# A change to a kernel

A Trainium2 kernel in raw Bass. Each change is traced through the code before it is run; then its result is given, and at the end why.

## The inputs

The reference program's inputs, by name, type and shape:

~~~text
x: float32 [16, 112, 256]
ctx_1024: float32 [16, 375, 256]
condB_tau: float32 [16]
fside_BxS2_0: float32 [16, 375]
L0_xcond_Wq: float32 [256, 256]
L0_xcond_bq: float32 [256]
L0_xcond_Wk: float32 [256, 256]
L0_xcond_bk: float32 [256]
L0_xcond_Wv: float32 [256, 256]
L0_xcond_bv: float32 [256]
L0_xcond_Wo: float32 [256, 256]
L0_xcond_bo: float32 [256]
L0_ffn_router_w: float32 [64, 256]
L0_ffn_e_bias: float32 [64]
L0_ffn_Wg: float32 [64, 256, 128]
L0_ffn_Wu: float32 [64, 256, 128]
L0_ffn_Wd: float32 [64, 128, 256]
L0_ffn_SWg: float32 [256, 256]
L0_ffn_SWu: float32 [256, 256]
L0_ffn_SWd: float32 [256, 256]
L1_xcond_Wq: float32 [256, 256]
L1_xcond_bq: float32 [256]
L1_xcond_Wk: float32 [256, 256]
L1_xcond_bk: float32 [256]
L1_xcond_Wv: float32 [256, 256]
L1_xcond_bv: float32 [256]
L1_xcond_Wo: float32 [256, 256]
L1_xcond_bo: float32 [256]
L1_ffn_Wg: float32 [8, 256]
L1_ffn_W1: float32 [8, 704, 256]
L1_ffn_W2: float32 [8, 256, 704]
L1_ffn_W3: float32 [8, 704, 256]
~~~

## The kernel

This version passes the check below. Parts that the changes do not touch are left out, as marked.

~~~python
from contextlib import ExitStack
import numpy as np
import concourse.bass as bass
import concourse.mybir as mybir
F32 = mybir.dt.float32
I32 = mybir.dt.int32
ALU = mybir.AluOpType
ACT = mybir.ActivationFunctionType
AX = mybir.AxisListType
P = 128
B, Q, S, D = 16, 112, 375, 256
KD = D // P
NH, DH = 16, 16
HPC = P // DH
ST, SP_ = 3, 125
TB = Q * B
EPS = 1e-5
# ... lines 18 to 33 stand in the diff
C_MH = 386
C_E = 387
C_END = 387 + 64
def constants():
    c = np.zeros((P, C_END), np.float32)
# ... lines 39 to 45 left out
    c[:, C_R0:C_R0 + L0.E] = np.arange(L0.E) * L0.region + P + 1
    c[:, C_R1:C_R1 + L1.E] = np.arange(L1.E) * L1.region + P + 1
# ... lines 48 to 50 left out
def build(nc, a, out, stop=None):
    ctx = ExitStack()
    def sb(name, shape, dt=F32):
        return ctx.enter_context(nc.sbuf_tensor(name, shape, dt))
    sems = {}
    def sem(name):
        if name not in sems:
            sems[name] = ctx.enter_context(nc.semaphore(name))
        return sems[name]
    with ctx:
        bank = [ctx.enter_context(nc.psum_tensor(f"bank{i}", [P, 512], F32)) for i in range(8)]
        con = sb("con", [P, C_END])
        ident = con[:, C_ID:C_ID + P]
        ones = sb("ones", [Q, P])
        resid = sb("resid", [Q, B, D])
# ... lines 66 to 74 left out
        tau = sb("tau", [P, B])
# ... lines 76 to 87 left out
        xnTall = kept[:, 0:KD * TB].rearrange("p (k t) -> p k t", k=KD)
# ... lines 89 to 93 left out
        eti = sb("eti", [P, 2], I32)
        wq = [sb(f"wq{l}", [P, KD, D]) for l in range(2)]
        wk = [sb(f"wk{l}", [P, KD, D]) for l in range(2)]
        wv = [sb(f"wv{l}", [P, KD, D]) for l in range(2)]
        wo = [sb(f"wo{l}", [P, KD, D]) for l in range(2)]
        bqk = [sb(f"bqk{l}", [P, 2, KD]) for l in range(2)]
        bvo = [sb(f"bvo{l}", [Q, 2, D]) for l in range(2)]
        rw = [sb(f"rw{l}", [P, KD, L.E]) for l, L in enumerate(LAYERS)]
        ebias = sb("ebias", [Q, L0.E])
        swu = sb("swu", [P, 2, KD, D])
        swd = sb("swd", [P, KD, D])
        EM = L0.E
# ... lines 106 to 124 left out
        keys = [sb(f"keys{l}", [Q, B, L.E]) for l, L in enumerate(LAYERS)]
        p8 = sb("p8", [Q, 8])
        idx = sb("idx", [Q, 2, 8], I32)
        eq = sb("eq", [Q, 8, EM])
        w8 = [sb(f"w8{l}", [Q, B, L.K]) for l, L in enumerate(LAYERS)]
        cnt = sb("cnt", [P, EM])
        ntile = sb("ntile", [P, EM])
# ... lines 132 to 138 left out
        et2 = sb("et2", [P, 2])
        ex2 = sb("ex2", [P, 2])
        use2 = sb("use2", [P, 2])
        act = sb("act", [P, EM])
        arank = sb("arank", [P, EM])
# ... lines 144 to 151 stand in the diff
        zrow = sb("zrow", [P, D])
        xb = sb("xb", [P, 4, D])
        xT = sb("xT", [P, 2, KD, P])
        sgate = sb("sgate", [P, 2, 448 * 2])
        hh = sb("hh", [P, 2, 448 * 2])
        hT = sb("hT", [P, 2, 6 * P])
        yb = sb("yb", [P, 4, D])
        ringbuf = sb("ringbuf", [P, max(L.ring * L.cols for L in LAYERS)])
# ... lines 160 to 166 stand in the diff
            if not (isinstance(value, int) and value <= 0):
                eng.wait_ge(s, value)
        def hold(eng):
            eng.sem_inc(s_held["dve" if eng is nc.vector else "pool"], 1)
# ... lines 171 to 177 stand in the diff
        s_sc, s_ttr, s_exp, s_t, s_pv = sem("scores_mm"), sem("scores_shifted"), sem("exp_done"), sem("probs_T"), sem("pv_mm")
        s_tev = sem("probsT_ev")
        s_oev = sem("attn_out_ev")
        s_var, s_rstd = [sem("var_q"), sem("var_x")], [sem("rstd_q"), sem("rstd_x")]
        s_veps = [sem("veps_q"), sem("veps_x")]
        s_xn, s_xn2, s_idx = sem("xn_done"), sem("xn2_done"), sem("slots_done")
        s_lgx, s_pl, s_sel = sem("logit_exp"), sem("probs_l1"), sem("chosen")
        s_scat = [sem(f"scattered{u}") for u in range(2)]
        s_free = sem("scatter_buffers_free")
        s_xall = sem("xnT_kept")
        s_dv = sem("dve_chain")
        s_gat = [sem(f"gathered{u}") for u in range(2)]
        s_cmb = sem("combined")
        s_route = sem("route_tables")
        s_tabo, s_tabi = sem("table_out"), sem("table_in")
        s_yi = sem("yidx_copied")
        s_zero = sem("zeros_written")
        s_wl = [[sem(f"w{l}_in{s}") for s in range(L.ring)] for l, L in enumerate(LAYERS)]
        s_wr = sem("experts_ready")
        s_xl = [sem(f"xtile_in{u}") for u in range(4)]
        s_yst = [sem(f"ytile_out{u}") for u in range(4)]
        s_txt, s_txe, s_gu, s_sil, s_h, s_ht, s_hte, s_dn, s_ye = (sem(x) for x in (
            "xtile_T", "xtile_T_ev", "gate_up_mm", "silu_done", "h_done", "h_T", "h_T_ev", "down_mm", "y_ev"))
        s_sgu, s_ssil, s_sh, s_sdn, s_sev = (sem(x) for x in ("sh_up_mm", "sh_silu", "sh_h", "sh_down_mm", "sh_ev"))
# ... lines 202 to 208 stand in the diff
        ROW = {"XT": 1, "Q": 1, "K0": 1, "K1": 1, "V01": 1, "V2": 1, "OT": -1, "O2T": -1, "OP": -1, "XT2": -1, "LG": -1, "RK": -2}
        BANK_JOBS = (("Q", "OT", "OP", "K0", "S15", "V01"), ("XT", "V2", "RK", "O2T", "K1", "XT2", "LG"))
        AHEAD_S, AHEAD_X, AHEAD_E = 3, 2, 1
        def score_bank(h):
            return h % 3 if h < NH - 1 else 6
        def in_layer(b, offset):
            return not isinstance(b, int) or 0 <= b + offset < B
        def bodies(eng, L, body, first, last):
            base = B * L.number
# ... lines 218 to 222 left out
                body(i * 2 + (base + 3), i * 2 + 3, 1)
            body(base + B - 2, B - 2, 0)
            body(base + B - 1, B - 1, 1)
            last()
# ... lines 227 to 255 stand in the diff
                    wait(sp, mm["V01"], n + 1)
                    wait(sp, s_dl, n + 1)
                    load_ctx(b + 2, u)
                with sp.Fori(0, (B - 2) // 2) as i:
                    step(i * 2 + base, i * 2, 0)
                    step(i * 2 + (base + 1), i * 2 + 1, 1)
            def tile_loads(L):
                l = L.number
# ... lines 264 to 266 left out
                sp.dma_start(tab_d[l].rearrange("k (c p) -> p k c", p=P), tabc[:, :, :], allow_slow_non_contiguous=True).then_inc(s_tabo, 16)
                sp.wait_ge(s_tabo, 16 * (l + 1))
                sp.dma_start(tabr[:, :, :], tab_d[l].rearrange("(o k) t -> o k t", o=1)).then_inc(s_tabi, 16)
                sp.wait_ge(s_tabi, 16 * (l + 1))
                sp.wait_ge(s_zero, 16 * 4)
                t0 = sum(M.tiles for M in LAYERS[:l])
                def load(t, u):
                    r = sp.value_load(tabr[0:1, 0, bass.ds(t, 1)], min_val=0, max_val=L.E * L.region)
                    need = sp.value_load(tabr[0:1, 2, bass.ds(t, 1)], min_val=1, max_val=L.E)
                    sp.wait_ge(s_wr, need + (L0.E if l else 0))
                    sp.dma_start(xb[:, u, :], xs_d[l][bass.ds(r, P), :]).then_inc(s_xl[u], 16)
                if l:
                    sp.wait_ge(s_txt, t0)
                for u in range(4):
                    load(u, u)
                with sp.Fori(0, L.tiles // 4 - 1) as i:
                    for u in range(4):
                        sp.wait_ge(s_txt, i * 4 + (t0 + u + 1))
                        load(i * 4 + (4 + u), u)
            def scat_count(l, n):
                return 16 * (L0.K * (n if l == 0 else B // 2) + (L1.K * n if l else 0))
            stream_ctx(L0)
            if stop == "attn0":
                sp.wait_ge(ev["RK"], B)
                sp.dma_start(out.rearrange("b q d -> q b d"), resid[:, :, :]).then_inc(s_out[0], 16)
                sp.wait_ge(s_out[0], 16)
                return
            tile_loads(L0)
# ... lines 295 to 298 left out
            stream_ctx(L1)
            if stop == "attn1":
                sp.wait_ge(ev["RK"], 2 * B)
                sp.dma_start(out.rearrange("b q d -> q b d"), resid[:, :, :]).then_inc(s_out[0], 16)
                sp.wait_ge(s_out[0], 16)
                return
            tile_loads(L1)
            def store(b, u, n):
                sp.wait_ge(s_cmb, n)
                sp.dma_start(out[bass.ds(b, 1)].rearrange("o q d -> (o q) d"), fin[:, u, :]).then_inc(s_out[u], 16)
# ... lines 309 to 314 left out
        def _(pe):
            M0, M1 = bank[6], bank[7]
            pe.wait_ge(s_con, 32)
# ... lines 318 to 326 left out
            def attention(L):
                l = L.number
                base = B * l
                def job(j, n, u, prev):
# ... lines 331 to 339 left out
                    elif j == "OP":
                        pe.wait_ge(ev["O2T"], n + 1)
                        last = project(M0[0:Q, 0:D], lambda k: o2T[:, k, :], lambda k: wo[l][:, k, :])
                    elif j == "XT":
# ... lines 344 to 349 stand in the diff
                    elif j in ("K0", "K1"):
                        m = int(j[1])
                        pe.wait_ge(s_ctx[u], ctx_count(n, u))
                        last = project((M0, M1)[m][:, 0:S], lambda k: wk[l][:, k, m * P:(m + 1) * P], lambda k: ctxT[:, u, k, :])
                    elif j in ("V01", "V2"):
                        dst = M0 if j == "V01" else M1
                        pe.wait_ge(s_ctx[u], ctx_count(n, u))
                        for t in ((0, 1) if j == "V01" else (2,)):
                            last = project(dst[0:SP_, t % 2 * D:(t % 2 + 1) * D], lambda k: ctxT[:, u, k, t * SP_:(t + 1) * SP_], lambda k: wv[l][:, k, :])
# ... lines 359 to 361 left out
                    elif j == "LG":
                        pe.wait_ge(ev["XT2"], n + 1)
                        last = project(M1[0:Q, 0:L.E], lambda k: xn2T[:, k, :], lambda k: rw[l][:, k, :])
                    elif j == "RK":
                        pe.wait_ge(s_sel, n + 1)
                        pe.matmul(M1[0:Q, 0:L.E], con[0:Q, C_TRI:C_TRI + Q], sel[:, 0:L.E], start=True, stop=True)
# ... lines 368 to 388 left out
                def pv(n, u, h):
# ... lines 390 to 392 left out
                        pe.wait_ge(ev["V2"], n + 1)
                        wait(pe, s_oev, n)
                    for t in range(ST):
                        last = pe.matmul(bank[5][32 * (h % 4):32 * (h % 4) + DH, h // 4 * Q:(h // 4 + 1) * Q], vv[:, u, t, h * DH:(h + 1) * DH],
# ... lines 397 to 403 stand in the diff
                    for j, prev in (("K0", []), ("K1", []), ("XT", [(ev["K1"], n + 1)]), ("V2", [(ev["XT"], n + 1)]), ("V01", [(ev["K0"], n + 1)]),
                                    ("Q", [(ev["V01"], n + 1)])):
# ... lines 406 to 411 stand in the diff
                        free = [[(ev["Q"], n + 1)], [(ev["V2"], n + 1)]]
                    elif not in_layer(b, -2):
                        free[1] = [(ev["K1"], n + 1)]
                    for h in range(NH):
# ... lines 416 to 434 left out
                def last():
# ... lines 436 to 440 left out
                    job("O2T", n, 1, [(ev["RK"], n)])
                    job("OP", n, 1, [(ev["OT"], n + 1)])
                    job("XT2", n, 1, [(ev["O2T"], n + 1)])
                    job("LG", n, 1, [(ev["XT2"], n + 1)])
# ... lines 445 to 450 stand in the diff
                    for m in range(KD):
                        pe.wait_ge(s_sh, i * 2 + (m + SH_CREDIT - 1))
                        for j in range(2):
                            last = project(bank[2 * m + j][:, 0:4 * Q], lambda k: swu[:, j, k, m * P:(m + 1) * P], lambda k: xnTall[:, k, bass.ds(i * (4 * Q), 4 * Q)])
                        last.then_inc(s_sgu, 1)
                    for r in range(4):
# ... lines 457 to 459 left out
                        project(bank[4 + r % 2][0:Q, 0:D], lambda k: hh[:, k, r * Q:(r + 1) * Q], lambda k: swd[:, k, :]).then_inc(s_sdn, 1)
            def experts(L):
                l = L.number
                t0 = sum(M.tiles for M in LAYERS[:l])
                pe.wait_ge(s_tabi, 16 * (l + 1))
# ... lines 465 to 474 left out
                def column(tl):
                    return pe.value_load(tabr[0:1, 1, bass.ds(tl, 1)], min_val=0, max_val=(L.ring - 1) * L.cols)
                def gate_up(t, u, col):
# ... lines 478 to 481 left out
                    if l == 0:
                        for k in range(KD):
                            last = pe.matmul(bank[u % 2][:, 0:2 * L.I], xT[:, u % 2, k, :], wcol[:, bass.ds(col + k * 2 * L.I, 2 * L.I)], start=(k == 0), stop=(k == KD - 1))
                        last.then_inc(s_gu, 1)
                    else:
                        half = L.I // 2
                        for c in range(2):
                            pe.wait_ge(s_h, (t - t0) * 2 + (L0.tiles - 1 + c))
                            for j in range(2):
                                for k in range(KD):
                                    last = pe.matmul(bank[2 * c + j][:, 0:half], xT[:, u % 2, k, :], wcol[:, bass.ds(col + (j * KD + k) * L.I + c * half, half)],
                                                     start=(k == 0), stop=(k == KD - 1))
                            last.then_inc(s_gu, 1)
                def h_T(t, u):
# ... lines 496 to 499 left out
                    else:
                        pe.wait_ge(s_h, (t - t0) * 2 + (L0.tiles + 2))
                        wait(pe, s_hte, t)
                        for c, w in enumerate(L.chunks):
                            last = pe.transpose(bank[5 + c // 4][0:w, c % 4 * P:(c % 4 + 1) * P], hh[:, 0, c * P:c * P + w], ident)
                        last.then_inc(s_ht, 1)
                def down(t, u, col):
                    pe.wait_ge(s_hte, t + 1)
                    wait(pe, s_ye, t - 1 if l == 0 else t)
                    wcol = ringbuf
                    y = bank[6 + u % 2] if l == 0 else bank[7]
                    for c, w in enumerate(L.chunks):
                        last = pe.matmul(y[:, 0:D], hT[0:w, u % 2, c * P:(c + 1) * P], wcol[0:w, bass.ds(col + 2 * L.up + c * D, D)],
                                         start=(c == 0), stop=(c == len(L.chunks) - 1))
                    last.then_inc(s_dn, 1)
# ... lines 515 to 524 stand in the diff
                    nxt = column(tl + 2) if ahead2 else None
                    if l == 0:
                        if ahead2:
                            xt(t + 2, (u + 2) % 4)
                        if behind:
                            down(t - 1, (u - 1) % 4, cols[-1])
                        h_T(t, u)
                    return {-1: cols[0], 0: cols.get(1), 1: nxt}
                xt(t0, 0)
                if l == 0:
                    xt(t0 + 1, 1)
                cols = {0: column(0), 1: column(1)}
                gate_up(t0, 0, cols[0])
                for u in range(4):
                    cols = body(t0 + u, u, u, cols, True, True, u > 0)
                with pe.Fori(0, n // 4 - 2) as i:
                    cols = {k: column(i * 4 + (4 + k)) for k in (-1, 0, 1)}
                    for u in range(4):
                        cols = body(i * 4 + (t0 + 4 + u), i * 4 + (4 + u), u, cols, True, True, True)
                cols = {k: column(n - 4 + k) for k in (-1, 0, 1)}
                for u in range(4):
                    cols = body(t0 + n - 4 + u, n - 4 + u, u, cols, u < 3, u < 2, True)
                down(t0 + n - 1, 3, cols[-1])
            pe.sem_inc(s_dn, 1)
            pe.sem_inc(s_sdn, SDN_CREDIT)
            attention(L0)
# ... lines 551 to 554 left out
            experts(L0)
            attention(L1)
# ... lines 557 to 559 left out
            experts(L1)
        @block.vector
        def _(dve):
            chain = {"base": 0, "n": 0}
            SPAN = 112
            def link(ins):
                chain["n"] += 1
                ins.then_inc(s_dv, 1)
                dve.wait_ge(s_dv, chain["base"] + chain["n"])
            def close():
                assert chain["n"] <= SPAN, chain["n"]
                if chain["n"] < SPAN:
                    dve.sem_inc(s_dv, SPAN - chain["n"])
# ... lines 573 to 579 left out
            dve.sem_inc(s_sh, SH_CREDIT)
            dve.sem_inc(s_sev, SEV_CREDIT)
            dve.wait_ge(s_con, 32)
            dve.wait_ge(s_x, 16)
            dve.tensor_scalar(taun[:, :], tau[:, :], -0.25, None, ALU.mult).then_inc(s_taun, 1)
            dve.wait_ge(s_taun, 1)
            def moments(j, src):
# ... lines 587 to 589 left out
                dve.sem_inc(s_var[j], 1)
            def norm(j, n, dst, src, signal):
                dve.wait_ge(s_rstd[j], n + 1)
                link(dve.tensor_scalar(dst, src, mv[:, j, 0:1], rstd[:, j:j + 1], ALU.subtract, ALU.mult))
                dve.sem_inc(signal, 1)
            def combine(m, b, u, count, final, part=0, parts=1):
                K = LAYERS[m].K
                if part == 0:
                    dve.wait_ge(s_gat[u], count)
                for k in range(K * part // parts, K * (part + 1) // parts):
                    dst = at(resid, b)
                    if final and k == K - 1:
                        wait(dve, s_out[u], (b - u) * 8)
                        dst = fin[:, u, :]
                    link(dve.scalar_tensor_tensor(dst, yg[:, u, k, :], at(w8[m], b)[:, k:k + 1], at(resid, b), ALU.mult, ALU.add))
                if part == parts - 1:
                    dve.sem_inc(s_cmb, 1)
            def attention(L):
                l, E, K = L.number, L.E, L.K
# ... lines 609 to 616 left out
                def job(j, n, b, u):
                    if j in mm:
                        dve.wait_ge(mm[j], n + 1)
                    if j == "OT":
# ... lines 621 to 623 left out
                        link(dve.tensor_tensor(o2[:, :], o2[:, :], bvo[l][:, 0, :], ALU.add))
                    elif j == "OP":
                        link(dve.tensor_tensor(at(resid, b), at(resid, b), bvo[l][:, 1, :], ALU.add))
                        link(dve.tensor_tensor(at(resid, b), bank[6][0:Q, 0:D], at(resid, b), ALU.add))
                        dve.sem_inc(ev[j], 1)
                        moments(1, at(resid, b))
                        return
                    elif j == "LN2":
                        wait(dve, s_free, n - 1 + FREE_CREDIT)
                        norm(1, n, xn2[:, u, :], at(resid, b), s_xn2)
                        return
                    elif j == "Q":
                        wait(dve, s_qblk, n)
                        for m in range(KD):
                            link(dve.tensor_scalar(qT[:, m, :], bank[6][:, m * Q:(m + 1) * Q], bqk[l][:, 0, m:m + 1], taun[:, bass.ds(b, 1)], ALU.add, ALU.mult))
# ... lines 639 to 642 left out
                    elif j == "SLOT":
# ... lines 644 to 648 left out
                        dve.sem_inc(s_idx, 1)
                        return
                    elif j == "W8":
                        link(dve.tensor_tensor(eq[:, 0:K, 0:E], key[:, 0:E].unsqueeze(1).to_broadcast([Q, K, E]), p8[:, 0:K].unsqueeze(2).to_broadcast([Q, K, E]), ALU.is_equal))
                        link(dve.tensor_tensor(eq[:, 0:K, 0:E], eq[:, 0:K, 0:E], coef[:, 0:E].unsqueeze(1).to_broadcast([Q, K, E]), ALU.mult))
                        link(dve.tensor_reduce(at(w8[l], b), eq[:, 0:K, 0:E], AX.X, ALU.add))
                        return
                    dve.sem_inc(ev[j], 1)
                def top_of_8(values, count):
# ... lines 658 to 661 left out
                    link(dve.tensor_tensor(cmpb[:, :, :], cmpb[:, :, :], con[0:Q, C_LT:C_LT + 64].rearrange("p (j i) -> p j i", j=8), ALU.mult))
# ... lines 663 to 665 left out
                def route(part, n):
                    if l == 0 and part == 0:
# ... lines 668 to 670 left out
                        link(dve.tensor_tensor(sfc[:, :], sc[:, :], ebias[:, :], ALU.add))
# ... lines 672 to 678 left out
                    elif l == 0 and part == 2:
# ... lines 680 to 686 left out
                        dve.sem_inc(s_sel, 1)
# ... lines 688 to 693 left out
                    elif part == 0:
# ... lines 695 to 697 left out
                        dve.sem_inc(ev["LG"], 1)
                        dve.sem_inc(s_pl, 1)
# ... lines 700 to 704 left out
                    elif part == 2:
                        top_of_8(sc[:, 0:E], K)
                        link(dve.tensor_copy(sel[:, 0:E], keep8[:, :]))
                        dve.sem_inc(s_sel, 1)
# ... lines 709 to 721 left out
                def extra(j, n, b, u):
                    if j[0] == "R" and j[1].isdigit():
                        route(int(j[1]), n)
                    elif j[0] == "C":
                        combine(0, b, u, (b - u) * (8 * L0.K) + 16 * L0.K, False, int(j[1]), 4)
                    elif j == "MOM":
                        moments(0, at(resid, b))
                    elif j == "LN1":
                        wait(dve, mm["XT"], n)
                        norm(0, n, xn[:, :], at(resid, b), s_xn)
                    else:
                        job(j, n, b, u)
# ... lines 734 to 740 stand in the diff
                        if l:
                            for part in range(4):
                                extra(f"C{part}", n, b, b)
                        extra("MOM", n, b, b)
                        extra("LN1", n, b, b)
                        if b == 0:
# ... lines 747 to 752 stand in the diff
                    for h in range(NH):
                        if h < NH - AHEAD_X:
                            ttr(n, u, h + AHEAD_X, n * NH + (h + AHEAD_X))
                        elif in_layer(b, 1):
# ... lines 757 to 771 left out
            def tables(L):
                l, E, K, R = L.number, L.E, L.K, float(L.region)
                start(SP_TAB[l])
                c = C_R1 if l else C_R0
                link(dve.tensor_tensor(cnt[:, 0:E], run[:, 0:E], con[:, c:c + E], ALU.subtract))
                def whole(t):
                    link(dve.tensor_scalar(t, t, 12582912.0, None, ALU.add))
# ... lines 779 to 784 stand in the diff
                while step < E:
                    link(dve.tensor_copy(dst[:, 0:step], src[:, 0:step]))
                    link(dve.tensor_tensor(dst[:, step:E], src[:, step:E], src[:, 0:E - step], ALU.add))
                    src, dst, step = dst, src, step * 2
# ... lines 789 to 793 left out
                total, last_active = cumt[:, E - 1:E], arank[:, E - 1:E]
                for j in range(2):
                    link(dve.tensor_scalar(le[:, 0:E], cumt[:, 0:E], con[:, C_T + j:C_T + j + 1], None, ALU.is_le))
# ... lines 797 to 799 left out
                    link(dve.scalar_tensor_tensor(lt2[:, 0:E], con[:, C_E:C_E + E], et[:, j:j + 1], back[:, 0:E], ALU.is_equal, ALU.mult))
                    link(dve.tensor_reduce(ex2[:, j:j + 1], lt2[:, 0:E], AX.X, ALU.add))
                link(dve.tensor_scalar(use2[:, :], et[:, :], E - 0.5, None, ALU.is_lt))
                link(dve.scalar_tensor_tensor(ex2[:, :], con[:, C_T:C_T + 2], float(P), ex2[:, :], ALU.mult, ALU.subtract))
                link(dve.tensor_scalar(ex2[:, :], ex2[:, :], -E * R, None, ALU.add))
                link(dve.tensor_tensor(ex2[:, :], ex2[:, :], use2[:, :], ALU.mult))
                link(dve.tensor_scalar(tabc[:, 0, :], ex2[:, :], E * R, None, ALU.add))
                link(dve.tensor_scalar(fix[:, 0:1], last_active, -1.0, None, ALU.add))
                link(dve.tensor_scalar(et2[:, :], et2[:, :], fix[:, 0:1], None, ALU.min))
                link(dve.tensor_scalar(tabc[:, 2, :], et2[:, :], 1.0, None, ALU.add))
# ... lines 810 to 815 stand in the diff
                link(dve.tensor_reduce(load2[:, 0:1], lt2[:, 0:E], AX.X, ALU.add))
                link(dve.tensor_tensor(lt2[:, 0:E], le[:, 0:E], cumt[:, 0:E], ALU.mult))
                link(dve.tensor_reduce(load2[:, 1:2], lt2[:, 0:E], AX.X, ALU.add))
                link(dve.tensor_scalar(fix[:, 0:1], total, -1.0, float(L.tiles), ALU.mult, ALU.add))
                link(dve.tensor_tensor(fix[:, 1:2], load2[:, 1:2], total, ALU.is_equal))
                link(dve.scalar_tensor_tensor(load2[:, 1:2], fix[:, 1:2], fix[:, 0:1], load2[:, 1:2], ALU.mult, ALU.add))
                link(dve.tensor_scalar(load2[:, 1:2], load2[:, 1:2], 1.0, None, ALU.add))
                link(dve.tensor_copy(tabc[:, 3, :], load2[:, :]))
                dve.sem_inc(s_route, 1)
                close()
            def output_rows(L, b):
                l, E = L.number, L.E
# ... lines 828 to 832 left out
            def shared():
                with dve.Fori(0, 4) as i:
# ... lines 835 to 841 left out
                    for r in range(4):
                        output_rows(L0, i * 4 + r)
                        dve.wait_ge(s_sdn, i * 4 + (r + 1 + SDN_CREDIT))
                        link(dve.tensor_tensor(at(resid, i * 4 + r), bank[4 + r % 2][0:Q, 0:D], at(resid, i * 4 + r), ALU.add))
                        dve.sem_inc(s_sev, 1)
                    close()
                dve.sem_inc(s_route, 1)
            def experts(L):
                l = L.number
                t0 = sum(M.tiles for M in LAYERS[:l])
                def xT_ev(t, u):
# ... lines 853 to 855 left out
                    else:
                        wait(dve, s_gu, (t - t0) * 2 + (GU_END - 2))
                    src = bank[2 + u % 2] if l == 0 else bank[4]
                    dve.tensor_copy(xT[:, u % 2, :, :].rearrange("p k t -> p (k t)"), src[:, 0:D]).then_inc(s_txe, 1)
                def h(t, u):
                    if l == 0:
                        dve.wait_ge(s_sil, t + 1)
                        wait(dve, s_ht, t - 1)
                        dve.tensor_tensor(hh[:, u % 2, 0:L.I], sgate[:, u % 2, 0:L.I], bank[u % 2][:, L.I:2 * L.I], ALU.mult).then_inc(s_h, 1)
                    else:
                        half = L.I // 2
                        for c in range(2):
                            dve.wait_ge(s_sil, (t - t0) * 2 + (GU_END + c + 1))
                            dve.wait_ge(s_ht, t)
                            dve.tensor_tensor(hh[:, 0, c * half:(c + 1) * half], sgate[:, 0, c * half:(c + 1) * half], bank[2 * c + 1][:, 0:half], ALU.mult).then_inc(s_h, 1)
                def hT_ev(t, u):
                    dve.wait_ge(s_ht, t + 1)
                    dve.wait_ge(s_dn, t)
# ... lines 874 to 876 left out
                n = L.tiles
                if l == 0:
                    xT_ev(t0, 0)
                    xT_ev(t0 + 1, 1)
                    h(t0, 0)
# ... lines 882 to 886 left out
                    for u in range(4):
                        body(t0 + u, u, True, True)
                    with dve.Fori(0, n // 4 - 2) as i:
                        for u in range(4):
                            body(i * 4 + (t0 + 4 + u), u, True, True)
                    for u in range(4):
                        body(t0 + n - 4 + u, u, u < 3, u < 2)
                else:
                    xT_ev(t0, 0)
# ... lines 896 to 900 left out
                    for u in range(4):
                        body(t0 + u, u, True)
                        start(SP_ROWS + u)
                        for b in range(4 * u, 4 * u + 4):
                            output_rows(L1, b)
                        close()
                    dve.sem_inc(s_route, 1)
                    with dve.Fori(0, n // 4 - 2) as i:
                        for u in range(4):
                            body(i * 4 + (t0 + 4 + u), u, True)
                    for u in range(4):
                        body(t0 + n - 4 + u, u, u < 3)
            GU_END = L0.tiles
            attention(L0)
            if stop == "attn0":
                return
            tables(L0)
            shared()
            experts(L0)
            attention(L1)
            if stop == "attn1":
                return
            tables(L1)
            experts(L1)
            def final(b, u):
                start(b + SP_FIN)
                combine(1, b, u, (b - u) * (8 * L1.K) + (16 * L1.K + 8 * L0.K * B), True)
# ... lines 928 to 934 left out
        def _(act):
            def attention(L):
                l = L.number
# ... lines 938 to 949 left out
                def job(j, n, u):
# ... lines 951 to 963 left out
                    elif j in ("K0", "K1"):
                        m = int(j[1])
                        act.activation(kT[:, u, m, :], bank[6 + m][:, 0:S], ACT.Identity, bias=bqk[l][:, 1, m:m + 1]).then_inc(ev[j], 1)
                    elif j == "LG":
                        act.activation(sg[:, 0:L.E], bank[7][0:Q, 0:L.E], ACT.Exp, scale=-1.0).then_inc(s_lgx, 1)
                        act.wait_ge(s_lgx, n + 1)
                        act.sem_inc(ev[j], 1)
                    elif j == "V01":
                        act.activation(vv[:, u, 0:2, :].rearrange("p t d -> p (t d)"), bank[6][0:SP_, :], ACT.Copy).then_inc(ev[j], 1)
                    elif j == "V2":
# ... lines 974 to 980 stand in the diff
                        exp(0, h, base * NH + h)
                def body(n, b, u):
                    for h in range(NH):
                        g = n * NH + h
# ... lines 985 to 1014 left out
            def experts(L):
                l = L.number
                t0 = sum(M.tiles for M in LAYERS[:l])
                n = L.tiles
                def silu(t, u):
                    if l == 0:
                        act.wait_ge(s_gu, t + 1)
                        wait(act, s_h, t - 1)
                        act.activation(sgate[:, u % 2, 0:L.I], bank[u % 2][:, 0:L.I], ACT.Silu).then_inc(s_sil, 1)
                    else:
                        half = L.I // 2
                        for c in range(2):
                            act.wait_ge(s_gu, (t - t0) * 2 + (L0.tiles + c + 1))
                            act.wait_ge(s_h, (t - t0) * 2 + (L0.tiles - 1 + c))
                            act.activation(sgate[:, 0, c * half:(c + 1) * half], bank[2 * c][:, 0:half], ACT.Silu).then_inc(s_sil, 1)
                def hT_ev(t, u):
                    act.wait_ge(s_ht, t + 1)
                    wait(act, s_dn, t)
                    act.activation(hT[:, u % 2, 0:P], bank[4 + u % 2][:, 0:P], ACT.Copy).then_inc(s_hte, 1)
                def y_ev(t, tl, u):
                    act.wait_ge(s_dn, t + 2)
# ... lines 1036 to 1039 left out
                    act.dma_start(y_d[l][bass.ds(tl * P, P), :], yb[:, u, :]).then_inc(s_yst[u], 16)
                if l == 0:
                    silu(t0, 0)
                def body(t, tl, u, ahead, behind):
                    if l == 0:
                        if ahead:
                            silu(t + 1, (u + 1) % 4)
                        if behind:
                            y_ev(t - 1, tl - 1, (u - 1) % 4)
                        hT_ev(t, u)
                    else:
                        silu(t, u)
                        if behind:
                            y_ev(t - 1, tl - 1, (u - 1) % 4)
                for u in range(4):
                    body(t0 + u, u, u, True, u > 0)
                with act.Fori(0, n // 4 - 2) as i:
                    for u in range(4):
                        body(i * 4 + (t0 + 4 + u), i * 4 + (4 + u), u, True, True)
                for u in range(4):
                    body(t0 + n - 4 + u, n - 4 + u, u, u < 3, True)
                y_ev(t0 + n - 1, n - 1, 3)
            act.wait_ge(s_con, 32)
            attention(L0)
# ... lines 1064 to 1066 left out
            experts(L0)
            attention(L1)
            if stop == "attn1":
                return
            experts(L1)
        @block.gpsimd
        def _(pool):
            pool.sem_inc(s_free, FREE_CREDIT)
            pool.sem_inc(s_xall, 1)
            pool.wait_ge(s_con, 32)
# ... lines 1077 to 1081 left out
            def spread_q(n, u):
                pool.wait_ge(ev["Q"], n + 1)
                wait(pool, s_sc, (n - 1) * NH)
                for m in range(KD):
                    last = pool.tensor_tensor(qblk[:, u, m, :, :], qT[:, m:m + 1, :].to_broadcast([P, HPC, Q]),
                                              con[:, C_HEAD:C_HEAD + HPC].unsqueeze(2).to_broadcast([P, HPC, Q]), ALU.mult)
                last.then_inc(s_qblk, 1)
            def keep_xnT(n, b):
                pool.wait_ge(ev["XT2"], n + 1)
                pool.tensor_copy(xnTall[:, :, bass.ds(b * Q, Q)], xn2T[:, :, :]).then_inc(s_xall, 1)
            def deviation(j, n):
# ... lines 1093 to 1096 left out
                pool.tensor_tensor(rstd[:, j:j + 1], veps[:, j:j + 1], con[0:Q, C_MH:C_MH + 1], ALU.pow).then_inc(s_rstd[j], 1)
            def scatter(L, n, u, part):
                pool.wait_ge(s_idx, n + 1)
                hold(pool)
                for k in range(L.K * part // 4, L.K * (part + 1) // 4):
                    pool.indirect_dma_start(xs_d[L.number], bass.IndirectOffsetOnAxis(ap=idx[:, u, k:k + 1], axis=0), xn2[:, u, :], None).then_inc(s_scat[u], 16)
            def gather(m, b, u, copies):
# ... lines 1104 to 1107 left out
                for k in range(LAYERS[m].K):
                    pool.indirect_dma_start(yg[:, u, k, :], None, y_d[m], bass.IndirectOffsetOnAxis(ap=yidx[:, u, k:k + 1], axis=0)).then_inc(s_gat[u], 16)
            def attention(L):
                l = L.number
                base = B * l
                def landed(b, u):
                    pool.wait_ge(s_scat[u], (b - u) * (8 * L.K) + 16 * (L.K + (L0.K * B // 2 if l else 0)))
                    pool.sem_inc(s_free, 1)
                def first():
                    delta(base, 0)
# ... lines 1118 to 1123 stand in the diff
                def body(n, b, u):
                    def part(p):
                        if in_layer(b, -2):
                            scatter(L, n - 2, u, p)
                    if in_layer(b, 1):
# ... lines 1129 to 1152 left out
                    landed(B - 2, 0)
                    for p in range(4):
                        scatter(L, n, 1, p)
                    landed(B - 1, 1)
                bodies(pool, L, body, first, last)
# ... lines 1158 to 1184 stand in the diff
            attention(L0)
            if stop == "attn0":
                return
            experts(L0)
            attention(L1)
            if stop == "attn1":
                return
            experts(L1)
# ... lines 1193 to 1199 left out
def layout(i):
    i = {k: np.asarray(v) for k, v in i.items()}
    a = {"con": constants(), "x": np.ascontiguousarray(i["x"].transpose(1, 0, 2)), "tau": i["condB_tau"], "delta": i["fside_BxS2_0"]}
    a["ctxT"] = np.ascontiguousarray(i["ctx_1024"].transpose(0, 2, 1).reshape(B, KD, P, S).transpose(0, 2, 1, 3).reshape(B, P, KD * S))
    for l in range(2):
        for n in "qkvo":
            a[f"w{n}{l}"] = chunks_first(i[f"L{l}_xcond_W{n}"].T)
        a[f"bqk{l}"] = np.ascontiguousarray(np.stack([i[f"L{l}_xcond_b{n}"].reshape(KD, P).T for n in "qk"], 1))
        a[f"bv{l}"], a[f"bo{l}"] = i[f"L{l}_xcond_bv"], i[f"L{l}_xcond_bo"]
    a["rw0"] = chunks_first(i["L0_ffn_router_w"].T)
    a["rw1"] = chunks_first(i["L1_ffn_Wg"].T)
    a["ebias"] = i["L0_ffn_e_bias"]
    a["swu"] = np.ascontiguousarray(np.stack([chunks_first(i["L0_ffn_SWg"]), chunks_first(i["L0_ffn_SWu"])], 1))
    a["swd"] = chunks_first(i["L0_ffn_SWd"])
    gu = np.stack([i["L0_ffn_Wg"], i["L0_ffn_Wu"]], 2).reshape(L0.E, KD, P, 2 * L0.I).transpose(0, 2, 1, 3).reshape(L0.E, P, -1)
    a["we0"] = np.ascontiguousarray(np.concatenate([gu, i["L0_ffn_Wd"]], 2))
    up = [i[f"L1_ffn_{n}"].transpose(0, 2, 1).reshape(L1.E, KD, P, L1.I).transpose(0, 2, 1, 3).reshape(L1.E, P, -1) for n in ("W1", "W3")]
    pad = len(L1.chunks) * P - L1.I
    down = np.pad(i["L1_ffn_W2"].transpose(0, 2, 1), ((0, 0), (0, pad), (0, 0))).reshape(L1.E, -1, P, D).transpose(0, 2, 1, 3).reshape(L1.E, P, -1)
    a["we1"] = np.ascontiguousarray(np.concatenate(up + [down], 2))
    return a
def kernel(**inputs):
# ... lines 1222 to 1225 left out
    aps = {n[3:]: nc.dram_tensor(n, v.shape, mybir.dt.from_np(v.dtype), kind="ExternalInput").ap() for n, v in arrays.items()}
    out = nc.dram_tensor("out", (B, Q, D), F32, kind="ExternalOutput").ap()
# ... lines 1228 to 1230 left out
~~~

## The check

Each version is built for the chip and then run in the instruction-level simulator with its race detector on. The run must end, and the outputs must be finite and agree with the reference within bounds. A version can fail by a data race, a semaphore race, a deadlock, NaN or inf, wrong values, a read of memory that it has not written, or a refusal by the build. The simulator fills memory that was never written with NaN and refuses most reads of bytes that still belong to an earlier tile. The race detector takes semaphore waits and drains, with what follows from them, as order. Queue order serves between TensorE's matmuls and transposes, except in the row-tile case below; on another engine it does not order a compute instruction's write after an earlier compute instruction's read, whatever the distance. It also counts as data races, when nothing orders them, two engines on one PSUM bank and 32-partition quadrant, reads included; two matmuls from different row tiles of one tiling mode into one bank and quadrant; and two Pool instructions in which different Q7 cores both read or both write the same 16 partitions, the cores being counted from each operand's start partition. A wait on an engine's compute instruction covers its earlier compute instructions. Most reads of SBUF or PSUM bytes last written under another tensor's name are refused, padding included.

## Change 1, to the kernel above

~~~diff
--- before.py
+++ after.py
@@ -18,16 +18,16 @@
 NX = 4
 BIG = 3.0e38
 class Layer:
-    def __init__(self, number, experts, chosen, inner, ring, unroll):
-        self.number, self.E, self.K, self.I, self.ring, self.unroll = number, experts, chosen, inner, ring, unroll
+    def __init__(self, number, experts, chosen, inner, ring, unroll, all_used):
+        self.number, self.E, self.K, self.I, self.ring, self.unroll, self.all_used = number, experts, chosen, inner, ring, unroll, all_used
         self.chunks = [min(P, inner - c) for c in range(0, inner, P)]
         self.region = P + TB
-        tiles = (TB * chosen + experts * (P - 1)) // P
+        tiles = (TB * chosen + experts * (P if all_used else P - 1)) // P
         self.tiles = -(-tiles // unroll) * unroll
         self.up = KD * inner
         self.cols = 2 * self.up + len(self.chunks) * D
-L0 = Layer(0, 64, 8, 128, 8, 4)
-L1 = Layer(1, 8, 2, 704, 2, 4)
+L0 = Layer(0, 64, 8, 128, 8, 4, False)
+L1 = Layer(1, 8, 2, 704, 2, 4, True)
 LAYERS = (L0, L1)
 TT = 256
 C_ID, C_TRI, C_HEAD, C_LT, C_T, C_R0, C_R1 = 0, 128, 240, 248, 312, 314, 378
@@ -144,8 +144,8 @@
         cumt = sb("cumt", [P, EM])
         load2 = sb("load2", [P, 2])
         fix = sb("fix", [P, 2])
-        tabc = sb("tabc", [P, 4, 2], I32)
-        tabr = sb("tabr", [1, 4, TT], I32)
+        tabc = sb("tabc", [P, 5, 2], I32)
+        tabr = sb("tabr", [1, 5, TT], I32)
         yidx_all = sb("yidx_all", [Q, B, 8], I32)
         yidx = sb("yidx", [Q, 2, 8], I32)
         fin = sb("fin", [Q, 2, D])
@@ -160,7 +160,7 @@
         ring = [ringbuf[:, 0:L.ring * L.cols].rearrange("p (r c) -> p r c", r=L.ring) for L in LAYERS]
         xs_d = [nc.dram_tensor(f"xs_d{l}", [L.E * L.region + P, D], F32, kind="Internal").ap() for l, L in enumerate(LAYERS)]
         y_d = [nc.dram_tensor(f"y_d{l}", [L.tiles * P, D], F32, kind="Internal").ap() for l, L in enumerate(LAYERS)]
-        tab_d = [nc.dram_tensor(f"tab_d{l}", [4, TT], I32, kind="Internal").ap() for l in range(2)]
+        tab_d = [nc.dram_tensor(f"tab_d{l}", [5, TT], I32, kind="Internal").ap() for l in range(2)]
         def at(t, i):
             return t[:, bass.ds(i, 1), :].rearrange("p o f -> p (o f)")
         def wait(eng, s, value):
@@ -171,7 +171,9 @@
         JOBS = ("OT", "O2T", "OP", "XT", "Q", "XT2", "K0", "LG", "K1", "V01", "V2", "RK")
         mm = {j: sem(j + "_mm") for j in JOBS}
         ev = {j: sem(j + "_ev") for j in JOBS}
-        s_con, s_wts, s_x = sem("constants_in"), sem("weights_in"), sem("x_in")
+        s_con, s_x = sem("constants_in"), sem("first_x_in")
+        s_wkv, s_wq, s_wts = ([sem(f"{n}{l}_in") for l in range(2)] for n in ("wkv", "wq", "rest"))
+        s_swts = sem("shared_weights_in")
         s_ctx = [sem(f"ctx_in{u}") for u in range(2)]
         s_ms = sem("memset_done")
         s_taun, s_dl, s_qblk = sem("tau_scaled"), sem("delta_scaled"), sem("qblk_done")
@@ -202,7 +204,7 @@
         s_out = [sem(f"out_done{u}") for u in range(2)]
         s_held = {e: sem(f"held_{e}") for e in ("dve", "pool")}
         FREE_CREDIT, SH_CREDIT, SEV_CREDIT, SDN_CREDIT = 1, 2, 2, 1
-        WTS0 = 19
+        WKV_IN, WQ_IN, REST_IN = 3 * 16, 16, (6 * 16, 4 * 16)
         TABLES_READY, ROWS_READY = (1, 3), (2, 4)
         SP_ATTN, SP_TAB, SP_SHARED, SP_ROWS, SP_FIN = (0, 23), (18, 41), 19, 42, 46
         STEP = {"XT": 0, "Q": 2, "V2": 2, "RK": 4, "OT": 4, "O2T": 6, "OP": 8, "K1": 9, "K0": 10, "XT2": 12, "LG": 14, "V01": 14}
@@ -227,29 +229,35 @@
         block = ctx.enter_context(nc.Block())
         @block.sync
         def _(sp):
-            sp.dma_start(con[:, :], a["con"]).then_inc(s_con, 16)
-            sp.dma_start(resid[:, :, :], a["x"]).then_inc(s_x, 16)
-            sp.dma_start(tau[:, :], a["tau"].partition_broadcast(P)).then_inc(s_con, 16)
             def load_ctx(b, u):
                 sp.dma_start(ctxT[:, u].rearrange("p k s -> p (k s)"), a["ctxT"][bass.ds(b, 1)].rearrange("o p f -> (o p) f")).then_inc(s_ctx[u], 16)
                 sp.dma_start(draw[:, u, :], a["delta"][bass.ds(b, 1), :].rearrange("o s -> (o s)").partition_broadcast(Q)).then_inc(s_ctx[u], 16)
-            def load_weights(l):
-                for t, n in ((wq, "wq"), (wk, "wk"), (wv, "wv"), (wo, "wo"), (rw, "rw")):
-                    sp.dma_start(t[l][:, :, :], a[f"{n}{l}"]).then_inc(s_wts, 16)
-                sp.dma_start(bqk[l][:, :, :], a[f"bqk{l}"]).then_inc(s_wts, 16)
-                for j, n in enumerate(("bv", "bo")):
-                    sp.dma_start(bvo[l][:, j, :], a[f"{n}{l}"].partition_broadcast(Q)).then_inc(s_wts, 16)
+            def load(s, l, *names):
+                tensors = {"wq": wq, "wk": wk, "wv": wv, "wo": wo, "rw": rw, "bqk": bqk}
+                for n in names:
+                    if n in tensors:
+                        sp.dma_start(tensors[n][l][:, :, :], a[f"{n}{l}"]).then_inc(s, 16)
+                    else:
+                        sp.dma_start(bvo[l][:, ("bv", "bo").index(n), :], a[f"{n}{l}"].partition_broadcast(Q)).then_inc(s, 16)
+            sp.dma_start(resid[:, 0:2, :], a["x"][:, 0:2, :]).then_inc(s_x, 16)
+            sp.dma_start(tau[:, :], a["tau"].partition_broadcast(P)).then_inc(s_con, 16)
+            sp.dma_start(con[:, :], a["con"]).then_inc(s_con, 16)
             load_ctx(0, 0)
-            load_weights(0)
-            sp.dma_start(ebias[:, :], a["ebias"].partition_broadcast(Q)).then_inc(s_wts, 16)
+            load(s_wkv[0], 0, "wk", "bqk", "wv")
+            load(s_wq[0], 0, "wq")
             load_ctx(1, 1)
+            load(s_wts[0], 0, "wo", "rw", "bv", "bo")
+            sp.dma_start(resid[:, 2:B, :], a["x"][:, 2:B, :]).then_inc(s_wts[0], 16)
+            sp.dma_start(ebias[:, :], a["ebias"].partition_broadcast(Q)).then_inc(s_wts[0], 16)
+            sp.dma_start(swu[:, :, :, :], a["swu"]).then_inc(s_swts, 16)
+            sp.dma_start(swd[:, :, :], a["swd"]).then_inc(s_swts, 16)
+            load(s_wkv[1], 1, "wk", "bqk", "wv")
+            load(s_wq[1], 1, "wq")
+            load(s_wts[1], 1, "wo", "rw", "bv", "bo")
             sp.wait_ge(s_ms, 4)
             for l, L in enumerate(LAYERS):
                 sp.dma_start(xs_d[l][0:L.E * L.region, :].rearrange("(e r) d -> r e d", e=L.E)[0:P], zrow[:, :].unsqueeze(1).to_broadcast([P, L.E, D])).then_inc(s_zero, 16)
                 sp.dma_start(xs_d[l][L.E * L.region:, :], zrow[:, :]).then_inc(s_zero, 16)
-            load_weights(1)
-            sp.dma_start(swu[:, :, :, :], a["swu"]).then_inc(s_wts, 16)
-            sp.dma_start(swd[:, :, :], a["swd"]).then_inc(s_wts, 16)
             def stream_ctx(L):
                 base = B * L.number
                 def step(n, b, u):
@@ -344,6 +352,7 @@
                         pe.wait_ge(s_xn, n + 1)
                         last = transposes(M1, xn, Q, D)
                     elif j == "Q":
+                        pe.wait_ge(s_wq[l], WQ_IN)
                         pe.wait_ge(ev["XT"], n + 1)
                         for m in range(KD):
                             last = project(M0[:, m * Q:(m + 1) * Q], lambda k: wq[l][:, k, m * P:(m + 1) * P], lambda k: xnT[:, k, :])
@@ -397,7 +406,7 @@
                                          pT[:, h % 2, t * Q:(t + 1) * Q], start=(t == 0), stop=(t == ST - 1), tile_position=(0, 32 * (h % 4)))
                     last.then_inc(s_pv, 1)
                 def first():
-                    pe.wait_ge(s_wts, 16 * WTS0)
+                    pe.wait_ge(s_wkv[l], WKV_IN)
                     if l:
                         pe.wait_ge(s_ye, L0.tiles)
                     n = base
@@ -406,6 +415,7 @@
                         job(j, n, 0, prev)
                     for h in range(AHEAD_S):
                         scores(n, 0, h)
+                    pe.wait_ge(s_wts[l], REST_IN[l])
                 def body(n, b, u):
                     free = [[(ev["V01"], n + 1)], [(ev["LG"], n - 1)]]
                     if not in_layer(b, -1):
@@ -445,6 +455,7 @@
                     job("RK", n, 1, [(ev["LG"], n + 1)])
                 bodies(pe, L, body, first, last)
             def shared():
+                pe.wait_ge(s_swts, 2 * 16)
                 pe.wait_ge(s_xall, B + 1)
                 pe.wait_ge(ev["RK"], B)
                 with pe.Fori(0, 4) as i:
@@ -515,10 +526,10 @@
                 n = L.tiles
                 def body(t, tl, u, cols, ahead1, ahead2, behind):
                     if l:
+                        if behind:
+                            down(t - 1, (u - 1) % 4, cols[-1])
                         if ahead1:
                             xt(t + 1, (u + 1) % 4)
-                        if behind:
-                            down(t - 1, (u - 1) % 4, cols[-1])
                         h_T(t, u)
                     if ahead1:
                         gate_up(t + 1, (u + 1) % 4, cols[1])
@@ -734,7 +745,6 @@
                 def first():
                     start(SP_ATTN[l])
                     c = C_R1 if l else C_R0
-                    dve.wait_ge(s_wts, 16 * WTS0)
                     link(dve.tensor_copy(run[:, 0:E], con[:, c:c + E]))
                     for b in range(2):
                         n = base + b
@@ -747,6 +757,7 @@
                             job("Q", n, 0, 0)
                     for h in range(AHEAD_X):
                         ttr(base, 0, h, base * NH + h)
+                    dve.wait_ge(s_wts[l], REST_IN[l])
                     close()
                 def body(n, b, u):
                     start(b + (SP_ATTN[l] + 1))
@@ -779,6 +790,8 @@
                     link(dve.tensor_scalar(t, t, -12582912.0, None, ALU.add))
                 link(dve.tensor_scalar(ntile[:, 0:E], cnt[:, 0:E], 127.0 - 63.5, 1.0 / P, ALU.add, ALU.mult))
                 whole(ntile[:, 0:E])
+                if L.all_used:
+                    link(dve.tensor_scalar(ntile[:, 0:E], ntile[:, 0:E], 1.0, None, ALU.max))
                 link(dve.tensor_scalar(act[:, 0:E], ntile[:, 0:E], 0.5, None, ALU.is_gt))
                 link(dve.scalar_tensor_tensor(cumA[:, 0:E], act[:, 0:E], 1024.0, ntile[:, 0:E], ALU.mult, ALU.add))
                 src, dst, step = cumA, cumB, 1
@@ -810,6 +823,8 @@
                 link(dve.tensor_copy(eti[:, :], et2[:, :]))
                 link(dve.tensor_scalar(eti[:, :], eti[:, :], L.ring - 1, None, ALU.bitwise_and))
                 link(dve.tensor_scalar(tabc[:, 1, :], eti[:, :], float(L.cols), None, ALU.mult))
+                link(dve.tensor_copy(tabc[:, 4, 0:1], last_active))
+                link(dve.tensor_copy(tabc[:, 4, 1:2], total))
                 link(dve.tensor_tensor(arank[:, 0:E], arank[:, 0:E], act[:, 0:E], ALU.subtract))
                 link(dve.scalar_tensor_tensor(le[:, 0:E], arank[:, 0:E], con[:, C_T:C_T + 1], act[:, 0:E], ALU.is_equal, ALU.mult))
                 link(dve.tensor_tensor(lt2[:, 0:E], le[:, 0:E], con[:, C_E:C_E + E], ALU.mult))
@@ -974,7 +989,7 @@
                         act.activation(vv[:, u, 2, :], bank[7][0:SP_, 0:D], ACT.Copy).then_inc(ev[j], 1)
                 OWN = ("O2T", "XT", "XT2", "K0", "K1", "LG", "V01", "V2")
                 def first():
-                    act.wait_ge(s_wts, 16 * WTS0)
+                    act.wait_ge(s_wkv[l], WKV_IN)
                     for j in ("K0", "K1", "XT", "V2", "V01"):
                         job(j, base, 0)
                     for h in range(AHEAD_E):
@@ -1118,6 +1133,9 @@
                     for b in range(2):
                         if l:
                             gather(0, b, b, b)
+                    if L.all_used:
+                        for s in range(L.ring):
+                            pool.dma_start(ring[l][:, s, :], a[f"we{l}"][s]).then_inc(s_wl[l][s], 16)
                     deviation(0, base)
                     spread_q(base, 0)
                     deviation(0, base + 1)
@@ -1158,27 +1176,37 @@
             def experts(L):
                 l = L.number
                 t0 = sum(M.tiles for M in LAYERS[:l])
-                pool.wait_ge(s_tabi, 16 * (l + 1))
-                def load(r, s):
-                    e = pool.value_load(tabr[0:1, 3, bass.ds(r, 1)], min_val=0, max_val=L.E - 1)
+                def load(e, s):
                     pool.dma_start(ring[l][:, s, :], a[f"we{l}"][bass.ds(e, 1)].rearrange("o p f -> (o p) f")).then_inc(s_wl[l][s], 16)
+                def expert_of(r):
+                    return pool.value_load(tabr[0:1, 3, bass.ds(r, 1)], min_val=0, max_val=L.E - 1)
                 def loaded(s, count):
                     pool.wait_ge(s_wl[l][s], count)
                     pool.sem_inc(s_wr, 1)
-                for s in range(L.ring):
-                    load(s, s)
+                if not L.all_used:
+                    pool.wait_ge(s_tabi, 16 * (l + 1))
+                    for s in range(L.ring):
+                        load(expert_of(s), s)
                 for s in range(L.ring):
                     loaded(s, 16)
+                pool.wait_ge(s_tabi, 16 * (l + 1))
                 lag = 1 if L.ring > 2 else 0
+                loads = pool.value_load(tabr[0:1, 4, 0:1], min_val=1, max_val=L.E)
                 with pool.Fori(0, L.E // L.ring - 1) as i:
                     for s in range(L.ring):
-                        done = pool.value_load(tabr[0:1, 3, bass.ds(i * L.ring + (TT // 2 + s), 1)], min_val=1, max_val=L.tiles + 1)
-                        pool.wait_ge(s_dn, done + t0)
-                        load(i * L.ring + (L.ring + s), s)
-                        if s >= lag:
-                            loaded(s - lag, i * 16 + 32)
-                    for s in range(L.ring - lag, L.ring):
-                        loaded(s, i * 16 + 32)
+                        r = i * L.ring + (L.ring + s)
+                        with pool.If((r) < loads):
+                            done = pool.value_load(tabr[0:1, 3, bass.ds(i * L.ring + (TT // 2 + s), 1)], min_val=1, max_val=L.tiles + 1)
+                            pool.wait_ge(s_dn, done + t0)
+                            load(expert_of(r), s)
+                            if not lag:
+                                loaded(s, i * 16 + 32)
+                        if lag and s:
+                            with pool.If((r - 1) < loads):
+                                loaded(s - 1, i * 16 + 32)
+                    if lag:
+                        with pool.If((i * L.ring + (2 * L.ring - 1)) < loads):
+                            loaded(L.ring - 1, i * 16 + 32)
                 pool.wait_ge(s_route, ROWS_READY[l])
                 for u in range(4):
                     pool.wait_ge(s_yst[u], (t0 + L.tiles) * 4)
~~~

### Trace

1. The hunks, in order:
   - `Layer` gains `all_used`. L0 is False and L1 is True, and the tile bound changes for L1.
   - `tabc`, `tabr` and `tab_d` grow from 4 to 5 rows.
   - `s_wts` splits into `s_wkv`, `s_wq` and `s_wts` per layer, plus `s_swts`. `s_x` now covers only batches 0 and 1 of `resid`.
   - `WTS0` gives way to `WKV_IN`, `WQ_IN` and `REST_IN`.
   - SP start-up loads are reordered, and the rest of `resid` goes on `s_wts[0]`.
   - PE waits are split across `Q`, `first` and `shared`.
   - PE layer-1 expert body: `down(t - 1)` now comes before `xt(t + 1)` (banks 7 and 4).
   - DVE waits `s_wts[l]` at the end of `first`.
   - `tables` gains a max and two copies into `tabc` row 4.
   - ACT waits `s_wkv`.
   - Pool prefetches the L1 ring in attention, and its expert loads become conditional.

2. Semaphore totals. `load(s_wkv[l], l, "wk", "bqk", "wv")` is three DMAs, 48, which equals `WKV_IN`. `wq` gives 16. `s_wts[0]` receives `wo`, `rw`, `bv`, `bo`, `resid[:, 2:B]` and `ebias`: six, 96. `s_wts[1]` receives four, 64. `s_swts` gets two, 32. `s_con` still gets `tau` and `con`, 32. Every wait asks for the full total, so no partial DMA count can satisfy one, which is the danger the Trainium skill's page on DMA describes for shared semaphores.

3. Does an engine read a weight before its wait? PE reads `wk` and `wv` after `s_wkv`, `wq` after the wait in job `Q`, and `wo` and `rw` in `body` after `pe.wait_ge(s_wts[l], REST_IN[l])`. The printed projections from `swu` and `swd` follow `s_swts`. ACT's `bqk` bias follows `act.wait_ge(s_wkv[l], WKV_IN)`. DVE's `Q` job reads `bqk` with no direct wait, but first does `dve.wait_ge(mm[j], n + 1)`; PE's Q matmul follows PE's `s_wkv` wait, so the order is transitive. `bvo` and `ebias` are used in the loop bodies, after DVE's closing wait in `first`.

4. Is `resid` read too early? DVE waits `s_x` for 16, and `first` runs `MOM` and `LN1` for b = 0 and 1 only, exactly `resid[:, 0:2, :]`. The first body handles later batches after `dve.wait_ge(s_wts[l], REST_IN[l])`. The two DMAs touch disjoint bytes.

5. Can start-up block itself? SP issues all weights before `sp.wait_ge(s_ms, 4)`, so no load awaits an engine that waits for it.

6. L1 tile bound. TB = 1792, so 3584 + 8 × 128 = 4608, and 4608/128 = 36, a multiple of 4. The sum of max(1, ceil(c/128)) is at most the sum of (c + 128)/128, that is 36. The older figure, 4600/128 = 35, also rounded to 36, so sizes do not change.

7. Tables. The max is an SBUF fp32 `tensor_scalar`, legal on VectorE. `last_active` is `arank[:, E - 1:E]`, and the copy into `tabc[:, 4, 0:1]` stands before `arank` is reduced by `act`. Both columns of row 4 are written, chained by `link`, before `s_route`. The rearrange puts the column-0, partition-0 value at `tabr[0, 4, 0]`, where Pool reads it. About sixty links against `SPAN = 112` leaves wide room; a few lines are left out, but not fifty links' worth.

8. PE reorder. `down(t-1)` waits `s_hte` ≥ t, met by hT_ev(t-1), whose transpose stands in PE body t-1. It also waits `s_ye` ≥ t-1, met by y_ev(t-2), which ACT reaches in its body t-1. Could it have needed `xt(t+1)` first? Its weights were covered at xt(t-1) through SP's `s_wr` wait and the tile load. ACT's y_ev(t-1) wants `s_dn` ≥ t+1, which down(t-1) gives with the initial credit. Silu(t+1) follows gate_up(t+1) in PE body t. At the ends, u = 0 skips `down` on the first tile and the final `down` remains outside. Banks 4 and 7 are separate.

9. L1 prefetch. `pool.dma_start(ring[l][:, s, :], a[f"we{l}"][s])` overwrites `ringbuf`, which L0 matmuls read. Pool gets there after `experts(L0)`, which ends on `pool.wait_ge(s_yst[u], (t0 + L.tiles) * 4)`. A y store follows y_ev, which follows the last `down`; therefore every L0 ring read is over. With all eight experts active, rank r is expert r, so slots 0 and 1 hold the right weights. `loaded(s, 16)` waits for them, and the loop counts 32, 48 and 64 follow.

10. Conditional loads with all 64 active. `loads` = 64. Iteration i = 0 loads ranks 8 to 15; `loaded(0)` follows load 9, and the tail test 15 < 64 completes slot 7 at count 32. Iteration i = 3 covers 32 to 39 and waits 80. Iteration i = 6 covers 56 to 63, the tail test is 63 < 64, and the count is 128. `s_wr` reaches 64. For L1, `lag` = 0, three iterations cover ranks 2 to 7, and eight increments bring `s_wr` to 72.

11. What if L0 has fewer active experts, say 60? Four increments are skipped and `s_wr` leaves L0 at 60, yet SP still does `sp.wait_ge(s_wr, need + (L0.E if l else 0))`. For need = 8 that wants 72 while only 68 arrive: a hang. No line in the end of `experts` makes up the count. So this version depends on the data. The check's inputs have 14336 choices over 64 experts, 224 on average, so an unused expert requires strong skew, from `ebias` for instance, whose values are not printed. The fault is real for such inputs but not shown to be met.

12. `tabr` reuse. Pool's row-4 read in L0 precedes its L0 completion and the L1 attention work feeding L1's `s_route`, so SP's second table DMA comes later. The new `tabc` writes follow the `tabc[:, 0, :]` write under the same ordering.

13. Weighing. The split waits, tile bound, prefetch and reorder close. The riskiest new access is the `ringbuf` prefetch, closed by the `s_yst` wait. The one fault found is the `s_wr` shortfall, a hang before the L1 experts finish if any L0 expert is unused. With balanced routing it is not met, so a pass is forecast with a hang as the main alternative.

Verdict before the run: it passes the check (chance of passing: 57 in 100).

### Result

The version deadlocked.

~~~text
DeadlockException: Deadlock detected!
simulate(): machine quiescent with 5 timeline(s) still parked — deadlock:
  Core 0: SP waits for PL, PL waits for PE, PE waits for SP.
  The program has branches, so an instruction said to be still to come may never run.
  Core 0: SP is stuck at I-13621 (FusedRegOps, just before kernel.py:285): experts_ready (Sem181) is 34 and must be >= 65. PL I-13427 (EventSemaphore, just after kernel.py:1180) would add 1, but comes 7 instructions after I-14103, where PL is stuck; 1 more instruction would add to it.
  Core 0: PL is stuck at I-14103 (FusedRegOps, just before kernel.py:1182): down_mm (Sem197) is 177 and must be >= 182. PE I-4681 (Matmult, kernel.py:523) would add 1, but comes 68 instructions after I-4482, where PE is stuck; 11 more instructions would add to it.
  Core 0: PE is stuck at I-4482 (EventSemaphore, just before kernel.py:480): xtile_in0 (Sem182) is 704 and must be >= 720. SP I-473 (DMACopy, kernel.py:285) would add 16, but comes 1 instruction after I-13621, where SP is stuck; 1 more instruction would add to it.
  Core 0: DVE is stuck at I-9687 (EventSemaphore, just before kernel.py:874): xtile_T (Sem190) is 176 and must be >= 177. PE I-4484 (Matmult, kernel.py:480) would add 1, but comes 2 instructions after I-4482, where PE is stuck; 11 more instructions would add to it.
  ... the rest is left out
~~~

## Trying a fix

Step 11 found this fault. SP's `experts_ready` (Sem181) is 34 where 65 is 1 + `L0.E`: L0 supplied 32 increments and the L1 prefetch two. Each rank must therefore be counted even when its load is skipped; the loads and their DMA waits can stay conditional.

~~~diff
--- before.py
+++ after.py
@@ -1201,11 +1201,15 @@
                             load(expert_of(r), s)
                             if not lag:
-                                loaded(s, i * 16 + 32)
+                                pool.wait_ge(s_wl[l][s], i * 16 + 32)
+                        if not lag:
+                            pool.sem_inc(s_wr, 1)
                         if lag and s:
                             with pool.If((r - 1) < loads):
-                                loaded(s - 1, i * 16 + 32)
+                                pool.wait_ge(s_wl[l][s - 1], i * 16 + 32)
+                            pool.sem_inc(s_wr, 1)
                     if lag:
                         with pool.If((i * L.ring + (2 * L.ring - 1)) < loads):
-                            loaded(L.ring - 1, i * 16 + 32)
+                            pool.wait_ge(s_wl[l][L.ring - 1], i * 16 + 32)
+                        pool.sem_inc(s_wr, 1)
                 pool.wait_ge(s_route, ROWS_READY[l])
                 for u in range(4):
~~~

L0 now always adds 8 + 7 × 8 = 64 and L1 adds 2 + 3 × 2 = 8. A used rank is still counted only after its own DMA wait, and unused ranks come last, beyond every `need`, so no early count can release a tile load. The increments stay in Pool order. The remaining risk is the L1 expert phase, which the hang hid: its reordered PE body and partly unprinted DVE body. Their printed waits form no cycle, so a pass is favoured. Chance of passing: 88 in 100.

The patched version passed the check.

The run confirms the cause and cures the fault; the patched version was not run on a chip. It adds no wait, and keeps the prefetch and the conditional loads. The cause says "must therefore be counted even when its load is skipped", but that is one choice: SP's wait could instead count each layer apart. The reordered PE body and the prefetch passed along with it, neither tested alone.

## Why change 1 failed

The rule comes from the code: a wait with a fixed offset for an earlier phase needs that phase to add exactly the offset. Before the change Pool's ring loop called `loaded` for all ranks, used or not, so layer 0 always added `L0.E`. A chip would hang too: the Trainium skill's page on debugging hangs names an unsatisfiable semaphore wait as a cause.

The trace in hindsight. Step 11 reached the exact fault and then discounted it: "The check's inputs have 14336 choices over 64 experts, 224 on average, so an unused expert requires strong skew". Balanced routing was assumed unchecked. The printed code spoke against it: only L1 is given `all_used`, forced by a max, while L0 is `False`, keeps `act` and `last_active`, and gets a `loads` count whose only use is to skip unused experts. Such an edit points to inputs where experts go unused, and one alone breaks the offset. Step 13 carried the discount into the forecast.

Step 10 tested only `loads` = 64 for L0; a trip with fewer belonged there. Step 11's example, 60 active and need = 8, reaches the right verdict but names too late a load: with 60, layer 1's two first increments make only 62, so the first layer-1 load, at need = 1, already lacks its 65, and the 68 never arrive.

Step 12's claim about `tabr` reuse was argued loosely, and SP's own order matters too; the runs report nothing against it. Step 9's ring prefetch also stands in the patched version, which passed.

To carry over. When increments of a running semaphore become conditional, find every wait that adds a fixed offset for the earlier phase and recount with fewer increments than the maximum; average load is no proof that every branch is taken.
